# A change to a kernel

A Trainium2 kernel in Tile. Each change is traced through the code before it is run; then its result is given, and at the end why.

## The inputs

The reference program's inputs, by name, type and shape:

~~~text
x: float32 [4, 512, 128, 64]
L0_conv_ln_attn_g: float32 [8192]
L0_conv_ln_attn_b: float32 [8192]
L0_conv_ln_freq_g: float32 [8192]
L0_conv_ln_freq_b: float32 [8192]
L0_conv_ln_time_g: float32 [8192]
L0_conv_ln_time_b: float32 [8192]
L0_conv_Wk: float32 [8192, 64]
L0_conv_Wv: float32 [8192, 64]
L0_conv_Wr: float32 [8192, 64]
L0_conv_Wo: float32 [64, 8192]
L0_conv_w_decay: float32 [64]
L0_conv_freq_W: float32 [64, 64, 3]
L0_conv_freq_b: float32 [64]
L0_conv_time_W: float32 [8192, 1, 3]
L0_conv_time_b: float32 [8192]
L0_conv_time_ln_g: float32 [8192]
L0_conv_time_ln_b: float32 [8192]
L0_conv_ffn_W1: float32 [64, 256]
L0_conv_ffn_b1: float32 [256]
L0_conv_ffn_W2: float32 [256, 64]
L0_conv_ffn_b2: float32 [64]
L1_conv_w_real: float32 [64, 128, 128]
L1_conv_w_imag: float32 [64, 128, 128]
~~~

## The kernel

This version passes the check below. Parts that the changes do not touch are left out, as marked.

~~~python
from contextlib import ExitStack, nullcontext
import numpy as np
import concourse.bass as bass
import concourse.tile as tile
from concourse import mybir
from concourse.masks import make_identity
from concourse._compat import with_exitstack
F32 = mybir.dt.float32
AF = mybir.ActivationFunctionType
ALU = mybir.AluOpType
PSUM = bass.MemoryType.PSUM
DRAM = bass.MemoryType.DRAM
P = 128
T = 512
NF = 128
H = 64
D = NF * H
NCH = D // P
SL = 512
NS = D // SL
NPR = NCH // 2
NT = T // P
S = 64
FF = 4 * H
M = 128
KMA = 25
HALO = KMA // 2
TURN = 16
MODES = np.concatenate([np.arange(0, M, 4), np.arange(2, M, 4), np.arange(1, M, 2)])
IMAG = np.roll(MODES, H)
HALVES = np.arange(D).reshape(-1, 2, 2, 2, H)
HALVES[:, 1] = HALVES[:, 1, :, ::-1].copy()
HALVES = HALVES.reshape(D)
EPS = 1e-5
G1, B1, G2, B2, G3, B3, TB, G4, B4, W0, W1, W2 = range(12)
@with_exitstack
def conv_seq_kernel(
    ctx: ExitStack,
    tc: tile.TileContext,
    x: bass.AP,
# ... lines 41 to 50 left out
    fb2: bass.AP,
    wri: bass.AP,
    dftv: bass.AP,
    dftd: bass.AP,
    dfte: bass.AP,
    idfte: bass.AP,
    idfto: bass.AP,
    avg: bass.AP,
    avgh: bass.AP,
    out: bass.AP,
):
    B = x.shape[0]
    dram = ctx.enter_context(tc.tile_pool(name="dram", bufs=1, space=DRAM))
    x4 = [dram.tile([T, D], F32, tag=f"x4_{b}", name=f"x4_{b}") for b in range(B)]
    after = layer0(tc, dram, x, xt, vecs, wkvr, wo, wdec, wconv, fbias, w1, fb1, w2, fb2, x4)
    layer1(tc, x4, wri, dftv, dftd, dfte, idfte, idfto, avg, avgh, out, after)
@with_exitstack
def layer0(ctx, tc, dram, x, xt, vecs, wkvr, wo, wdec, wconv, fbias, w1, fb1, w2, fb2, x4):
    nc = tc.nc
    B = x.shape[0]
    x2d = [dram.tile([NCH, P, T], F32, tag=f"x2_{b}", name=f"x2_{b}") for b in range(B)]
    tod = [dram.tile([NCH, P, T], F32, tag=f"to_{b}", name=f"to_{b}") for b in range(B)]
    cgd = dram.tile([NCH, 2, P], F32, tag="cgd", name="cgd")
    decay = ctx.enter_context(tc.tile_pool(name="decay", bufs=1))
    fr = ctx.enter_context(tc.tile_pool(name="fr", bufs=3))
    wxp = ctx.enter_context(tc.tile_pool(name="wxp", bufs=2))
    const = ctx.enter_context(tc.tile_pool(name="const", bufs=1))
    bk = ctx.enter_context(tc.tile_pool(name="bk", bufs=2))
    rowp = ctx.enter_context(tc.tile_pool(name="rowp", bufs=1))
    tiny = ctx.enter_context(tc.tile_pool(name="tiny", bufs=2))
    ps_a = ctx.enter_context(tc.tile_pool(name="ps_a", bufs=1, space=PSUM))
    ps_c = ctx.enter_context(tc.tile_pool(name="ps_c", bufs=1, space=PSUM))
    ps_s = ctx.enter_context(tc.tile_pool(name="ps_s", bufs=1, space=PSUM))
    ps_m = ctx.enter_context(tc.tile_pool(name="ps_m", bufs=1, space=PSUM))
    ps_p = ctx.enter_context(tc.tile_pool(name="ps_p", bufs=1, space=PSUM))
    def two(pool, tag):
        return pool.tile([P, 2, SL], F32, tag=tag, name=tag)
    ident = const.tile([P, P], F32, name="ident")
    make_identity(nc, ident)
    mhalf = const.tile([P, NT], F32, name="mhalf")
    nc.gpsimd.memset(mhalf, -0.5)
    ones = const.tile([P, 32], F32, name="ones")
    nc.gpsimd.memset(ones, 1.0)
    pick = const.tile([P, 2], F32, name="pick")
    nc.gpsimd.memset(pick, 0.0)
    for q in range(4):
        nc.gpsimd.memset(pick[32 * q : 32 * q + 1, q % 2 : q % 2 + 1], 1.0 / D)
    onesd = const.tile([P, 1], F32, name="onesd")
    nc.gpsimd.memset(onesd, 1.0 / D)
    def load(name, src):
        t = const.tile(list(src.shape), F32, name=name)
        nc.scalar.dma_start(t, src)
        return t
    vec = load("vec", vecs)
# ... lines 105 to 111 left out
    sel = fr.tile([P, 2, 2, S], F32, name="sel", bufs=1)
# ... lines 113 to 117 left out
    decb = decay.tile([P, T], F32, name="decb")
    nc.vector.tensor_copy(decb, dec.to_broadcast([P, T]))
    cgs = [fr.tile([P, P], F32, name=f"cg{k}", bufs=1) for k in range(3)]
    for cg in cgs:
        nc.gpsimd.memset(cg, 0.0)
    at_one = const.tile([P, 2], F32, name="at_one")
    nc.vector.tensor_reduce(at_one[:, 0:1], ident.rearrange("p (q k) -> p q k", k=32)[:, :, 1], mybir.AxisListType.X, ALU.add)
    nc.vector.tensor_scalar(at_one[:, 1:2], at_one[:, 0:1], -1.0, 1.0, ALU.mult, ALU.add)
    cbias = const.tile([P, NCH], F32, name="cbias")
    tb_all = vec[:, TB, :]
    fix = vec[:, G3 : B3 + 1, :].rearrange("p k c -> p c k")
    AHEAD = 14
    halves = [slice(0, H), slice(H, P)]
    def neighbours(q, c):
        return (c - 1, q), (c + 1, 1 - q)
    def rows_of(q, d):
        return 1 - q if d < 0 else q
    def prepare():
        both = rowp.tile([P, SL], F32, tag="rg", name="both")[:, 0:P].rearrange("p (k c) -> p k c", k=2)
        pcs = two(ps_c, "c"), two(ps_m, "m")
        for k, v in ((0, G2), (1, B2)):
            for r in range(2):
                for q in range(2):
                    j = r if q == 0 else 1 - r
                    o, src = pcs[r][:, k, 0:NCH], vec[:, v, :]
                    at = slice(2 * q + j, NCH, 4)
                    nc.tensor.matmul(
                        o[:, at], lhsT=wc_sb[:, q, 0:P], rhs=src[:, at], start=q == 0, stop=True,
                        skip_group_check=True,
                    )
                for q in range(2):
                    j = r if q == 0 else 1 - r
                    for d, n in neighbours(q, 0):
                        first, last = 2 * q + j, 2 * q + j + NCH - 4
                        first, last = first + 4 * (first + d < 0), last - 4 * (last + d >= NCH)
                        qn = (first + d) // 2 % 2
                        rs = halves[rows_of(qn, d)]
                        nc.tensor.matmul(
                            pcs[r][halves[n], k, first : last + 1 : 4], lhsT=wc_sb[rs, qn, P:],
                            rhs=vec[rs, v, first + d : last + d + 1 : 4], start=False, stop=True,
                            skip_group_check=True,
                        )
        for r in range(2):
            for q in range(2):
                at = slice(2 * q + (r if q == 0 else 1 - r), NCH, 4)
                nc.vector.tensor_scalar_mul(both[:, 0, at], pcs[r][:, 0, at], -1.0)
                nc.vector.tensor_scalar(both[:, 1, at], pcs[r][:, 1, at], fb_sb, None, ALU.add)
# ... lines 165 to 167 left out
        cgt = rowp.tile([P, SL], F32, tag="state", name="cgt")[:, 0:P]
# ... lines 169 to 171 left out
        t012 = rowp.tile([P, SL], F32, tag="rg", name="t012")[:, 0 : 3 * NCH].rearrange("p (k c) -> p k c", k=3)
# ... lines 173 to 183 left out
    sums = {}
    def rsqrt(rs, var):
        nc.gpsimd.tensor_scalar(rs, var, EPS, None, ALU.add)
        nc.gpsimd.tensor_tensor(rs, rs, mhalf, ALU.pow)
    def cols(name):
        return tiny.tile([P, NT], F32, tag=name, name=name)
    def spread(ps, col):
        for t in range(NT):
            nc.tensor.matmul(
                ps[:, t * P : (t + 1) * P], lhsT=col[:, t : t + 1].to_broadcast([P, P]), rhs=ident,
                start=True, stop=True,
            )
    def add_up(st, i, pair, squares, first, last):
        for j in range(2):
            for k, src in ((0, pair), (1, squares)):
                q = 2 * j + k
                nc.tensor.matmul(
                    st[32 * q : 32 * q + 32, :], lhsT=ones, rhs=src[:, j, :],
                    start=first, stop=last,
                )
    def finish(st, bank, tag):
        s_sb = rowp.tile([P, SL], F32, tag="s", name="s_sb")
        nc.scalar.copy(s_sb, st)
        yield CHAIN
        pm = bank()
# ... lines 209 to 213 left out
        me = tiny.tile([P, NT, 2], F32, tag=f"me{tag}", name="me")
        nc.vector.tensor_copy(me.rearrange("p t k -> p (t k)"), pm[:, 0 : 2 * NT])
        return me[:, :, 0], me[:, :, 1]
    def moments(mean, square, tag):
        var, rs, mrs = cols(f"var{tag}"), cols(f"rs{tag}"), cols(f"mrs{tag}")
        nc.vector.tensor_tensor(var, mean, mean, ALU.mult)
        nc.vector.tensor_tensor(var, square, var, ALU.subtract)
        rsqrt(rs, var)
        nc.vector.tensor_tensor(mrs, mean, rs, ALU.mult)
        return rs, mrs
    def rows(bank, a, b, names):
        both = rowp.tile([P, 2, SL], F32, tag=names, name=names)
        for k, col in enumerate((a, b)):
            pb = bank()
            spread(pb, col)
            nc.scalar.copy(both[:, k, :], pb)
            yield CHAIN
        return both[:, 0, :], both[:, 1, :]
    def pair_of(row):
        return row.unsqueeze(1).to_broadcast([P, 2, SL])
    def load_x(b, i):
        xp = fr.tile([P, 2, SL], F32, tag="xp", name="xp")
        nc.sync.dma_start(xp, xt[b, 2 * i : 2 * i + 2].rearrange("c p t -> p c t"))
        return xp
    def spare(tag, n):
        if tag in ("wk", "wx"):
            return wxp.tile([P, 2, n], F32, tag=tag, name=tag, bufs=2 if tag == "wk" else 3)
        return fr.tile([P, 2, n], F32, tag=tag, name=tag, bufs=4 if tag == "z" else 3)
    def c_bank():
        return two(ps_c, "c")
    def of_a():
        return two(ps_a, "a")[:, 0, :]
    def of_p():
        return ps_p.tile([P, SL], F32, tag="p", name="p")
# ... lines 248 to 261 left out
    after = {"sync": []}
    def project(b):
        pa = two(ps_m, "m") if b == 1 else two(ps_a, "a")
        held[0] = b == 1
        if b == 0:
            psum_w = ps_p.tile([P, SL], F32, tag="p", name="psum_w")
        stt = rowp.tile([P, NT, NS, 6], F32, tag="stt", name="stt")
        def token_major(i, xk):
            s, h = i // 2, i % 2 * 2
            nc.sync.dma_start(
                xk, x[b, h * P : (h + 2) * P, s * SL : (s + 1) * SL].rearrange("(t p) d -> p t d", p=P)
            )
            return xk
        def statistics(i, xk):
            s, h = i // 2, i % 2 * 2
            for t in range(2):
                stats = nc.vector.bn_stats(stt[:, h + t, s, :], xk[:, t, :])
                if b > 1:
                    tc.keep_in_program_order(stats)
        def weights(i):
            if i < NPR:
                w = spare("wx", SL).rearrange("p k n -> p (k n)").rearrange("p (c s) -> p c s", c=4)
                nc.sync.dma_start(w, wkvr[2 * i : 2 * i + 4, :, 0 : 4 * S].rearrange("c p s -> p c s"))
                for k in range(2):
                    ws[i + k] = w[:, 2 * k : 2 * k + 2, :]
        def scale_weights(i, wq, pinned=False):
            for j in range(2):
                w = wq[:, j, 0 : 3 * S]
                scaled = nc.vector.tensor_scalar_mul(w, w, vec[:, G1, 2 * i + j : 2 * i + j + 1])
                if pinned:
                    tc.keep_in_program_order(scaled)
        ws, xps, xks = {}, {}, {}
# ... lines 294 to 343 left out
        kvrg = rowp.tile([P, 2, SL], F32, tag="kvrg", name="kvrg")
# ... lines 345 to 347 left out
    def scan(b):
        kvrg, stt, *left = projected.pop(b)
        bank = of_p if b == 1 else of_a
# ... lines 351 to 353 left out
        mv = tiny.tile([P, NT, 2], F32, tag="mv", name="mv")
# ... lines 355 to 361 left out
        if b == 0:
            psum_w, = left
            w_sb = rowp.tile([P, SL], F32, tag="rg", name="w_sb")
            nc.vector.tensor_copy(w_sb[0 : S + 2, 0 : 4 * S + 3], psum_w[0 : S + 2, 0 : 4 * S + 3])
            twice = rowp.tile([P, SL], F32, tag="state", name="twice")
# ... lines 367 to 380 left out
            gw = sums["gw"] = const.tile([P, 3], F32, name="gw")
            bw = sums["bw"] = const.tile([P, 3], F32, name="bw")
# ... lines 383 to 385 left out
            qo = sums["qo"] = const.tile([P, S + 1], F32, name="qo")
# ... lines 387 to 408 left out
        rg = rowp.tile([P, SL], F32, tag="rg", name="rg")
# ... lines 410 to 414 left out
        state = rowp.tile([P, SL], F32, tag="state", name="state")
        nc.vector.tensor_tensor_scan(state, decb, kv[:, 0, :], 0.0, ALU.mult, ALU.add)
        rst = rowp.tile([P, SL], F32, tag="rst", name="rst", bufs=2)
# ... lines 418 to 421 left out
        hs = rowp.tile([P, SL], F32, tag="rg", name="hs")
# ... lines 423 to 437 left out
    def attend_and_convolve(b):
# ... lines 439 to 441 left out
        if not whole:
            nc.vector.tensor_scalar(mb, mb, at_one[:, 1:2], at_one[:, 0:1], ALU.mult, ALU.add)
        x1s, zs, ws, waiting = {}, {}, {}, {}
        def attend(i):
            xp = load_x(b, i)
            wo_sb = fr.tile([P, P], F32, tag="wo", name="wo_sb")
# ... lines 448 to 454 left out
            x1 = x1s[i] = fr.tile([P, 2, SL], F32, tag="x1", name="x1")
            nc.vector.tensor_tensor(x1, at, xp, ALU.add)
            z = fr.tile([P, 2, SL], F32, tag="z", name="z", bufs=4)
# ... lines 458 to 462 left out
        def scaled(i):
            for j in range(2 * (not whole)):
                at = H * (j ^ i % 2)
                nc.sync.dma_start(cgs[i % 3][at : at + 2, :], cgd[2 * i + j])
            wcs = fr.tile([P, 2, P + H], F32, tag="wcs", name="wcs")
            for j in range(2):
                c = 2 * i + j
                ws[c] = wcs[:, j, :]
                nc.scalar.mul(wcs[:, j, :], wc_sb[:, i % 2, :], vec[:, G2, c : c + 1])
        def convolve(i):
            cv = c_bank() if i % 2 or held[0] else two(ps_m, "m")
            for j in range(2 * (not whole)):
                rs = halves[j ^ i % 2]
                for hs in halves:
                    nc.tensor.matmul(
                        cv[hs, j, :], lhsT=cgs[i % 3][rs, hs], rhs=mb[rs, :], start=True, stop=False
                    )
            def own(start):
                for j in range(2):
                    c = 2 * i + j
                    nc.tensor.matmul(cv[:, j, :], lhsT=ws[c][:, 0:P], rhs=zs[c], start=start, stop=True, skip_group_check=whole)
# ... lines 484 to 508 left out
            sq2 = bk.tile([P, 2, SL], F32, tag="sq", name="sq2")
# ... lines 510 to 516 left out
        for i in range(NPR + 3):
# ... lines 518 to 529 left out
            if i == 3:
                st = ps_s.tile([P, SL], F32, tag="s", name="st")
                free_s[0] = False
            if i > 2:
                add_up(st, i - 3, *waiting.pop(i - 3), i == 3, i == NPR + 2)
                yield 1.0
            if b == 0 and i >= NPR and i < NPR + 2:
# ... lines 537 to 540 left out
    def fetch(tag, src, b, i):
        t = bk.tile([P, 2, SL], F32, tag=tag, name=tag, bufs=3 if tag == "kx" else 2)
        last_fetch[0] = nc.sync.dma_start(t, src[b][2 * i : 2 * i + 2].rearrange("c p t -> p c t"))
        return t
    def normed(b, i, x2, xr, rb, mb, pinned=False):
        nc.sync.dma_start(x2, x2d[b][2 * i : 2 * i + 2].rearrange("c p t -> p c t"))
        first = nc.vector.tensor_tensor(xr, x2, pair_of(rb), ALU.mult)
        if pinned:
            tc.keep_in_program_order(first)
        nc.vector.tensor_tensor(xr, xr, pair_of(mb), ALU.subtract)
    def tapped(b, i, xr, to, pinned=False):
        for j in range(2):
            c = slice(2 * i + j, 2 * i + j + 1)
# ... lines 554 to 564 left out
        nc.gpsimd.dma_start(tod[b][cc].rearrange("c p t -> p c t"), to)
    def convolve_ahead(b, bank):
        rb, mb = yield from rows(bank, *carried[b], "rm3")
        ahead[b] = rb, mb
        for i in range(AHEAD):
            xr = spare("x1", SL)
            normed(b, i, xr, xr, rb, mb, True)
            yield
            tapped(b, i, xr, spare("z", SL), True)
            yield
    def convolve_time(b):
        bank = of_a if b == B - 1 else of_p
# ... lines 577 to 585 left out
        for k in range(n + 2):
            while waiting and waiting[0][0] == k - 2:
                add_up(st, 0, *waiting.pop(0)[1:], added == 0, added == NPR - 1)
                added += 1
            if k < n:
                if b == B - 1:
                    x2, xr, to, sq = spare("xp", SL), spare("x1", SL), spare("z", SL), two(bk, "sq")
                else:
                    x2 = bk.tile([P, 2, SL], F32, tag="kx", name="x2", bufs=3)
                    xr, to = two(bk, "kd"), bk.tile([P, 2, SL], F32, tag="k3", name="to", bufs=3)
                    sq = bk.tile([P, 2, SL], F32, tag="sq4", name="sq4", bufs=2)
                normed(b, made + k, x2, xr, rb, mb, made > 0 and k < 4)
                tapped(b, made + k, xr, to)
                nc.scalar.activation(sq, to, AF.Square)
                waiting.append((k, to, sq))
                i = k * made // n
                if i != (k + 1) * made // n:
                    to = fetch("kh", tod, b, i)
                    sq = bk.tile([P, 2, SL], F32, tag="mid", name="sq5", bufs=4)
                    nc.scalar.activation(sq, to, AF.Square)
                    waiting.append((k, to, sq))
            yield 7.0 * (NPR + 2) / (n + 2)
        mean, sq = yield from finish(st, bank, 4)
# ... lines 609 to 611 left out
    def residual(b, i):
        rb, mb = scale[b]
        x2 = fetch("kx", x2d, b, i)
        to = fetch("kh", tod, b, i)
        d = two(bk, "kd")
        nc.vector.tensor_tensor(d, to, pair_of(rb), ALU.mult)
        nc.vector.tensor_tensor(d, d, pair_of(mb), ALU.subtract)
        return x2, d
    def add_residual(b, i, x2, d):
        x3 = spare("z", SL) if b == B - 1 and i < 2 else bk.tile([P, 2, SL], F32, tag="k3", name="x3", bufs=3)
        for j in range(2):
            c = slice(2 * i + j, 2 * i + j + 1)
            tc.keep_in_program_order(nc.scalar.activation(
                d[:, j, :], d[:, j, :], AF.Identity, bias=vec[:, B4, c], scale=vec[:, G4, c]
            ))
        nc.vector.tensor_tensor(x3, d, x2, ALU.add)
        return x3
    def open_feed(b):
        last = b == B - 1
        scale[b] = yield from rows(of_a if last else of_p, *causal.pop(b), "rm3" if last else "rm4")
        opened[b] = {}
        for i in range(2):
            opened[b][i] = add_residual(b, i, *residual(b, i))
            yield CHAIN
    def feed_forward(b):
# ... lines 637 to 639 left out
        turn = [0]
# ... lines 641 to 643 left out
        def unit():
            turn[0] ^= 1
            return two(ps_m, "m") if turn[0] else c_bank()
        def widen(i, q):
# ... lines 648 to 655 left out
            mid = mids[i, q] = bk.tile([P, 2, SL], F32, tag="mid", name="mid", bufs=4)
# ... lines 657 to 659 left out
        def narrow(i, q):
            if q == 0:
                sums2[i] = of_p(), ps_s.tile([P, SL], F32, tag="s", name="pb")
# ... lines 663 to 669 left out
            if q < 3:
                return
            x3 = x3s.pop(i)
            if lag > 1:
                pair = spare("wx", SL)
                x4s[i] = [pair[:, j, :] for j in range(2)]
            else:
                x4s[i] = [bk.tile([P, SL], F32, tag="x4t", name="x4t", bufs=3) for _ in range(2)]
            for j, pa in enumerate(sums2.pop(i)):
                summed = nc.vector.scalar_tensor_tensor(x4s[i][j], pa, fb2_sb, x3[:, j, :], ALU.add, ALU.add)
            if i == NPR - 3:
                after["vector"] = summed.ins
        def store(i):
            pt = unit()
            for j, x4t in enumerate(x4s.pop(i)):
                for t in range(NT):
                    nc.tensor.transpose(pt[:, j, t * P : (t + 1) * P], x4t[:, t * P : (t + 1) * P], ident)
            s = i // 2
            if i % 2 == 0:
                obs[s] = bk.tile([P, NT, SL], F32, tag="ob", name="ob")
            o = obs[s][:, :, i % 2 * 2 * P : (i % 2 + 1) * 2 * P].rearrange("p t (j w) -> p j t w", j=2)
            pt = pt.rearrange("p j (t w) -> p j t w", t=NT)
            if i % 2:
                for h in range(2):
                    nc.scalar.copy(o[:, :, :, halves[1 - h]], pt[:, :, :, halves[h]])
                nc.gpsimd.dma_start(
                    x4[b][:, s * SL : (s + 1) * SL].rearrange("(t p) d -> p t d", p=P), obs.pop(s)
                )
            else:
                nc.scalar.copy(o, pt)
        early = None
        done = 0.0
# ... lines 702 to 704 left out
        for i in range(NPR + lag):
            if i >= lag:
                store(i - lag)
            for q in range(4):
                done += quarter
                if i < NPR:
# ... lines 711 to 714 left out
                    if i + 2 < NPR and q == 1:
                        coming = residual(b, i + 2)
                        if b == B - 1 and i % 4 == 2:
                            after["sync"].append(last_fetch[0].ins)
                    if i + 2 < NPR and q == 3:
                        x3s[i + 2] = add_residual(b, i + 2, *coming)
# ... lines 721 to 724 left out
                if q == 3 or narrowly:
                    yield done
                    done = 0.0
        feeding[0] = False
    CHAIN = 6.0
    BLOCKED = -1.0
    def run(b, stages):
        for stage, share in stages:
            for weight in stage(b):
                if weight == CHAIN or stage is attend_and_convolve:
                    narrowly.add((stage, b))
                elif weight != BLOCKED:
                    narrowly.discard((stage, b))
                yield BLOCKED if weight == BLOCKED else weight * share / whole[stage]
            narrowly.discard((stage, b))
    def in_turn(leads, *pairs):
        at, running = [0.0, 0.0], [None, None]
        def step(k):
            n = int(at[k])
            b, *stages = pairs[n][k]
            if running[k] is None:
                first = stages[0][0]
                if first in needed and b not in needed[first]:
                    return False
                running[k] = run(b, stages)
            share = next(running[k], None)
            if share == BLOCKED:
                return False
            if share is None:
                running[k] = None
# ... lines 755 to 757 left out
            return True
        while min(at) < len(pairs):
            n = int(at[0])
            lead = leads[n] + (leads[n + 1] - leads[n]) * (at[0] - n) if n < len(pairs) else 0.0
            k = 1 if at[1] < at[0] + lead else 0
            if at[k] >= len(pairs) or not step(k):
                step(1 - k)
    def nothing(b):
        yield 1.0
    J, Z, A, C, O, F = project, scan, attend_and_convolve, convolve_time, open_feed, feed_forward
# ... lines 768 to 774 left out
        for _ in project(0):
# ... lines 776 to 790 left out
def layer1(ctx, tc, x4, wri, dftv, dftd, dfte, idfte, idfto, avg, avgh, out, after):
    nc = tc.nc
    B = len(x4)
    CG = 4
    G = 2
    dft = ctx.enter_context(tc.tile_pool(name="dft", bufs=1))
    slabs = ctx.enter_context(tc.tile_pool(name="slabs", bufs=2))
    io = ctx.enter_context(tc.tile_pool(name="io", bufs=2))
    const = ctx.enter_context(tc.tile_pool(name="const1", bufs=1))
    spec = ctx.enter_context(tc.tile_pool(name="spec", bufs=1))
    ps = ctx.enter_context(tc.tile_pool(name="ps", bufs=4, space=PSUM))
    def load(pool, eng, name, src):
        t = pool.tile(list(src.shape), F32, name=name)
        eng.dma_start(t, src)
        return t
    dftv_sb = load(dft, nc.sync, "dftv_sb", dftv)
    dftd_sb = load(dft, nc.sync, "dftd_sb", dftd)
    dfte_sb = load(dft, nc.sync, "dfte_sb", dfte)
    idfte_sb = load(const, nc.scalar, "idfte_sb", idfte)
    idfto_sb = load(const, nc.scalar, "idfto_sb", idfto)
    avg_sb = load(const, nc.scalar, "avg_sb", avg)
    avgh_sb = load(const, nc.scalar, "avgh_sb", avgh)
    def bank(tag):
        return ps.tile([P, SL], F32, tag=tag, name=tag)
    def by_c(row):
        return row.rearrange("p (a c l) -> p a l c", c=H, l=2)
    def by_n(row):
        return row.rearrange("p (a l c) -> p a l c", c=H, l=2)
    def evacuate(i, dst, src):
        if i % 2:
            nc.scalar.copy(dst, src)
        else:
            nc.vector.tensor_copy(dst, src)
    def slab(b, s):
        xin = slabs.tile([P, NT, SL], F32, tag="big", name="xin", bufs=5)
        nc.sync.dma_start(
            xin, x4[b][:, s * SL : (s + 1) * SL].rearrange("(c p) d -> p c d", p=P)
        )
        return xin
    def shifted_slab(b, s):
        xin = slabs.tile([P, NT, SL], F32, tag="big", name="xin", bufs=5)
        c = slice(s * SL, (s + 1) * SL)
        nc.sync.dma_start(xin[TURN:P, 0, :], x4[b][0 : P - TURN, c])
        nc.sync.dma_start(xin[0:TURN, 0, :], x4[b][T - TURN : T, c])
        nc.sync.dma_start(xin[:, 1:NT, :], x4[b][P - TURN : T - TURN, c].rearrange("(c p) d -> p c d", p=P))
        return xin
    def behind(b, s, ins):
        return tc.issue_after(ins) if b == 0 and s < 5 else nullcontext()
    def transform(b, xf):
        for g in range(NS // 2):
            edge = io.tile([P, SL], F32, tag="edge", name="edge")
            uv, ev, pf = [], [], []
            for k in range(2):
                s = 2 * g + k
                c = slice(s * SL, (s + 1) * SL)
                with behind(b, s, after["sync"][min(s, 4) + 2]):
                    xin = shifted_slab(b, s)
                ends = xin[0 : 2 * TURN, 0, :]
                if k == 0:
                    first = ends
                with behind(b, s, after["scalar"]):
                    for q in (32,) if k == 0 else (H, H + 32):
                        nc.scalar.copy(edge[q : q + 2 * TURN, :], ends)
                u = io.tile([P, 2, SL], F32, tag="uv0", name="u")
                v = slabs.tile([P, 2, SL], F32, tag="uv1", name="v")
                with behind(b, s, after["vector"]):
                    nc.vector.tensor_tensor(v, xin[:, 0:2, :], xin[:, 2:4, :], ALU.subtract)
                nc.vector.tensor_tensor(u, xin[:, 0:2, :], xin[:, 2:4, :], ALU.add)
                t = io.tile([P, 2, SL], F32, tag="ev", name="ev")
                for i, op in enumerate((ALU.add, ALU.subtract)):
                    nc.vector.tensor_tensor(t[:, i, :], u[:, 0, :], u[:, 1, :], op)
                uv.append(v)
                ev.append(t)
                pf.append([bank("ab"[g % 2]), bank("ab"[g % 2])])
            for k in range(2):
                for i in range(2):
                    for r in range(2):
                        h = 1 - r
                        nc.tensor.matmul(
                            pf[k][r][h * H : (h + 1) * H, :], lhsT=dftd_sb[:, i, r, :], rhs=uv[k][:, i, :],
                            start=(i == 0), stop=False,
                        )
            for k in range(2):
                for i in range(2):
                    for r in range(2):
                        q = r * H + i * H // 2
                        nc.tensor.matmul(
                            pf[k][r][q : q + H // 2, :], lhsT=dftv_sb[:, i, r, :], rhs=ev[k][:, i, :],
                            start=True, stop=False,
                        )
            for k in range(2):
                for r in range(2):
                    at = slice(k * H + 32 * r, k * H + 32 * r + 2 * TURN)
                    for h in range(2):
                        hs = slice(h * H, (h + 1) * H)
                        nc.tensor.matmul(
                            pf[k][r][hs, :], lhsT=dfte_sb[at, hs], rhs=edge[at, :] if k + r else first,
                            start=False, stop=True,
                        )
            for k in range(2):
                s = 2 * g + k
                for r in range(2):
                    nc.scalar.copy(by_c(xf[:, r, s * SL : (s + 1) * SL]), by_n(pf[k][r]))
    def mix(xf):
        xc = xf.rearrange("p b r (a c l) -> p b r a c l", c=H, l=2)
        for g in range(H // CG):
            w = slabs.tile([P, CG, 2, 2, M], F32, tag="big", name="w", bufs=5)
            nc.sync.dma_start(w, wri[:, g * CG : (g + 1) * CG, :, :, :])
            w4 = w[:, :, 1, 0, :].rearrange("p c (n i m) -> p c n i m", n=2, i=2)[:, :, :, 0, :]
            for t in (w4, w[:, :, 1, 1, 0:H]):
                nc.gpsimd.tensor_scalar(t, t, -1.0, 0.0, ALU.mult, ALU.add)
            for q in range(CG // 2):
                c0 = g * CG + 2 * q
                py = [bank("b"), bank("b")]
                for r in range(2):
                    for j in range(2):
                        o = py[r][:, j * G * NF : (j + 1) * G * NF]
                        nc.tensor.matmul(
                            o, lhsT=w[:, 2 * q + j, 0, r, :], rhs=xc[:, :, 0, :, c0 + j, :], start=True,
                            stop=False,
                        )
                        nc.tensor.matmul(
                            o, lhsT=w[:, 2 * q + j, 1, r, :], rhs=xc[:, :, 1, :, c0 + j, :],
                            start=False, stop=True,
                        )
                for r in range(2):
                    for b in range(G):
                        evacuate(
                            b,
                            xc[:, b, r, :, c0 : c0 + 2, :],
                            py[r].rearrange("p (c b a l) -> p b a c l", c=2, b=G, l=2)[:, b],
                        )
    def invert(b, xf):
        halves = {}
        def waves(s):
            c = slice(s * SL, (s + 1) * SL)
            ev, od = [bank("a"), bank("a")], [bank("a"), bank("a")]
            for h in range(2):
                hs = slice(h * H, (h + 1) * H)
                nc.tensor.matmul(ev[h], lhsT=idfte_sb[hs, :], rhs=xf[hs, 0, c], start=True, stop=True)
            for i in range(2):
                nc.tensor.matmul(od[i], lhsT=idfto_sb[:, i, :], rhs=xf[:, 1, c], start=True, stop=True)
            even = io.tile([P, 2, SL], F32, tag="ev", name="even")
            two = io.tile([P, SL], F32, tag="even", name="two")
            nc.scalar.copy(two, ev[1])
            halves[s] = []
            for i, op in enumerate((ALU.add, ALU.subtract)):
                nc.vector.tensor_tensor(even[:, i, :], ev[0], two, op)
            for i in range(2):
                pm = (slabs if i else io).tile([P, 2, SL], F32, tag=f"uv{i}", name="pm")
                for k, op in enumerate((ALU.add, ALU.subtract)):
                    nc.vector.tensor_tensor(pm[:, k, :], even[:, i, :], od[i], op)
                halves[s].append(pm)
        def trends(s):
            c = slice(s * SL, (s + 1) * SL)
            xin = slab(b, s)
            halo = io.tile([P, SL], F32, tag="edge", name="halo")
            for j in range(NT):
                at = 32 * j
                if j > 0:
                    nc.sync.dma_start(halo[at : at + HALO, :], x4[b][j * P - HALO : j * P, c])
                    at += HALO
                if j + 1 < NT:
                    nc.sync.dma_start(halo[at : at + HALO, :], x4[b][(j + 1) * P : (j + 1) * P + HALO, c])
            po = [bank("b") for _ in range(NT)]
            for j in range(NT):
                nc.tensor.matmul(po[j], lhsT=avg_sb[:, j, :], rhs=xin[:, j, :], start=True, stop=False)
            for j in range(NT):
                at = slice(32 * j, 32 * j + (HALO if j in (0, NT - 1) else 2 * HALO))
                nc.tensor.matmul(po[j], lhsT=avgh_sb[at, :], rhs=halo[at, :], start=False, stop=True)
            pm = halves.pop(s)
            for j in range(NT):
                nc.vector.tensor_tensor(by_n(xin[:, j, :]), by_n(po[j]), by_c(pm[j % 2][:, j // 2, :]), ALU.add)
            nc.gpsimd.dma_start(out[b, :, c].rearrange("(c p) d -> p c d", p=P), xin)
        for s in range(NS + 1):
            if s < NS:
                waves(s)
            if s > 0:
                trends(s - 1)
    with tc.manual_schedule(engines={nc.tensor.engine}):
        for b0 in range(0, B, G):
            xf = spec.tile([P, G, 2, D], F32, tag="xf", name="xf")
            for b in range(G):
                transform(b0 + b, xf[:, b, :, :])
            mix(xf)
            for b in range(G):
                invert(b0 + b, xf[:, b, :, :])
def _constants():
    a = np.zeros((T, T))
    for t in range(T):
        for s in range(t - HALO, t + KMA - HALO):
            a[t, min(max(s, 0), T - 1)] += 1.0 / KMA
    around = np.zeros((T, T))
    for t in range(T):
        for s in range(t - HALO, t + KMA - HALO):
            around[t, s % T] += 1.0 / KMA
    k, n = MODES, np.arange(T)
    angle = 2.0 * np.pi * ((k[:, None] * n[None, :]) % T) / T
    waves = np.stack([np.cos(angle), -np.sin(angle)])
    dft = waves @ (np.eye(T) - around)
    at = np.concatenate([np.arange(T - TURN, T), np.arange(TURN)])
    edge = (waves @ (around - a))[:, :, at]
    dfte = np.stack([edge[0].T, np.roll(edge[1], H, axis=0).T])
    dft = np.roll(dft, TURN, axis=2)
    weight = np.where(k == 0, 1.0, 2.0)[:, None] / T
    idft = waves * weight
    idft[1, k == 0] = 0.0
    q = H // 2
    idfte = np.concatenate([idft[r, i : i + q, :P] for i in (0, q) for r in range(2)])
    idfto = np.concatenate([idft[r, H:, : T // 2] for r in range(2)])
    tiles = [slice(i * P, (i + 1) * P) for i in range(NT)]
    avg = np.stack([a[s, s].T for s in tiles], axis=1)
    avgh = np.zeros((NT, 32, P))
    for j, s in enumerate(tiles):
        at = [t for t in range(s.start - HALO, s.start) if t >= 0]
        at += [t for t in range(s.stop, s.stop + HALO) if t < T]
        avgh[j, : len(at)] = a[s][:, at].T
    c = {
        "dftv": dft[:, :H, :P].reshape(2, 2, H // 2, P).transpose(3, 1, 0, 2),
        "dftd": dft[:, H:, : T // 2].reshape(2, H, 2, P).transpose(3, 2, 0, 1),
        "dfte": np.concatenate([dfte.reshape(2 * 32, M)] * 2),
        "idfte": idfte,
        "idfto": idfto.reshape(M, 2, P),
        "avg": avg,
        "avgh": avgh.reshape(P, P),
    }
    return {n: v.astype(np.float32) for n, v in c.items()}
def _inputs(x, i):
    def cols(v):
        return v[HALVES].reshape(NCH, P).T
    time_w = i["time_W"].reshape(D, 3)
    vecs = [i[n] for n in ("ln_attn_g", "ln_attn_b", "ln_freq_g", "ln_freq_b", "ln_time_g")]
    vecs += [i[n] for n in ("ln_time_b", "time_b", "time_ln_g", "time_ln_b")]
    vecs += [time_w[:, k] for k in range(3)]
    wkvr = [i["Wk"], i["Wv"], i["Wr"], i["Wo"].T, i["ln_attn_g"][:, None], i["ln_attn_b"][:, None]]
    wo = i["Wo"][:, HALVES].reshape(S, NPR, 2, P).transpose(2, 0, 1, 3)
    taps = i["freq_W"].transpose(2, 1, 0)
    wconv = np.zeros((P, 2, 3 * H), np.float32)
    for q in range(2):
        for a in range(2):
            sa = slice((a ^ q) * H, (a ^ q) * H + H)
            for b in range(2):
                wconv[sa, q, (b ^ q) * H : (b ^ q) * H + H] = taps[a - b + 1]
            wconv[sa, q, 2 * H :] = taps[2 - 2 * a]
    planes = []
    for rows, parts in ((MODES, ("w_real", "w_imag")), (IMAG, ("w_imag", "w_real"))):
        w = [i[n][:, rows][..., MODES] for n in parts]
        planes += [[v[..., q : q + H // 2] for q in (0, H // 2) for v in w], [v[..., H:] for v in w]]
    wri = np.stack([np.concatenate(p, axis=2) for p in planes], axis=2)
    b = x.shape[0]
    a = {
        "x": x.reshape(b, T, D),
        "xt": x.reshape(b, T, D).transpose(0, 2, 1)[:, HALVES].reshape(b, NCH, P, T),
        "vecs": np.stack([cols(v) for v in vecs], axis=1),
        "wkvr": np.concatenate(wkvr, axis=1)[HALVES].reshape(NCH, P, 4 * S + 2),
        "wo": wo.reshape(P, NPR, P),
        "wdec": np.concatenate([i["w_decay"]] * 2)[:, None],
        "wconv": wconv,
        "fbias": np.concatenate([i["freq_b"]] * 2)[:, None],
        "w1": np.concatenate([i["ffn_W1"]] * 2, axis=0),
        "fb1": np.concatenate([i["ffn_b1"].reshape(4, H).T] * 2),
        "w2": np.concatenate([i["ffn_W2"].reshape(4, H, H).transpose(1, 0, 2)] * 2),
        "fb2": np.concatenate([i["ffn_b2"]] * 2)[:, None],
        "wri": wri.reshape(H, M, 2, 2, M).transpose(1, 0, 2, 3, 4),
        **_constants(),
    }
    return {n: np.ascontiguousarray(v) for n, v in a.items()}
def kernel(**inputs):
    import concourse.bacc as _bacc
    from concourse.bass_utils import run_bass_kernel_spmd as _run
    given = {n.split("_conv_", 1)[-1]: np.asarray(v) for n, v in inputs.items()}
    x = given.pop("x")
    arrays = _inputs(x, given)
    nc = _bacc.Bacc("TRN2", target_bir_lowering=False, num_devices=1)
    args = [nc.dram_tensor(f"in_{n}", v.shape, F32, kind="ExternalInput").ap() for n, v in arrays.items()]
    args.append(nc.dram_tensor("out_0", (x.shape[0], T, D), F32, kind="ExternalOutput").ap())
    with tile.TileContext(nc) as tc:
        conv_seq_kernel(tc, *args)
    r = _run(nc, [{f"in_{n}": v for n, v in arrays.items()}], core_ids=[0])
    return r.results[0]["out_0"].reshape(x.shape)
~~~

## The check

Each version is built for the chip and then run in the instruction-level simulator with its race detector on. The run must end, and the outputs must be finite and agree with the reference within bounds. A version can fail by a data race, a semaphore race, a deadlock, NaN or inf, wrong values, a read of memory that it has not written, or a refusal by the build. The simulator fills memory that was never written with NaN and refuses most reads of bytes that still belong to an earlier tile. Tile gives a tile its slot at its first write; tiles of one tag take their slots in the order in which the code first writes them, while other ready work may be reordered; a deadlock over slots is found when the kernel is built. The race detector takes semaphore waits and drains, with what follows from them, as order. Queue order serves between TensorE's matmuls and transposes, except in the row-tile case below; on another engine it does not order a compute instruction's write after an earlier compute instruction's read, whatever the distance. It also counts as data races, when nothing orders them, two engines on one PSUM bank and 32-partition quadrant, reads included; two matmuls from different row tiles of one tiling mode into one bank and quadrant; and two Pool instructions in which different Q7 cores both read or both write the same 16 partitions, the cores being counted from each operand's start partition. A wait on an engine's compute instruction covers its earlier compute instructions. Most reads of SBUF or PSUM bytes last written under another tensor's name are refused, padding included.

## Change 1, to the kernel above

~~~diff
--- before.py
+++ after.py
@@ -27,7 +27,6 @@
 HALO = KMA // 2
 TURN = 16
 MODES = np.concatenate([np.arange(0, M, 4), np.arange(2, M, 4), np.arange(1, M, 2)])
-IMAG = np.roll(MODES, H)
 HALVES = np.arange(D).reshape(-1, 2, 2, 2, H)
 HALVES[:, 1] = HALVES[:, 1, :, ::-1].copy()
 HALVES = HALVES.reshape(D)
@@ -798,7 +797,7 @@
     io = ctx.enter_context(tc.tile_pool(name="io", bufs=2))
     const = ctx.enter_context(tc.tile_pool(name="const1", bufs=1))
     spec = ctx.enter_context(tc.tile_pool(name="spec", bufs=1))
-    ps = ctx.enter_context(tc.tile_pool(name="ps", bufs=4, space=PSUM))
+    ps = ctx.enter_context(tc.tile_pool(name="ps", bufs=2, space=PSUM))
     def load(pool, eng, name, src):
         t = pool.tile(list(src.shape), F32, name=name)
         eng.dma_start(t, src)
@@ -810,17 +809,12 @@
     idfto_sb = load(const, nc.scalar, "idfto_sb", idfto)
     avg_sb = load(const, nc.scalar, "avg_sb", avg)
     avgh_sb = load(const, nc.scalar, "avgh_sb", avgh)
-    def bank(tag):
-        return ps.tile([P, SL], F32, tag=tag, name=tag)
+    def banks(tag):
+        return ps.tile([P, 2, SL], F32, tag=tag, name=tag)
     def by_c(row):
         return row.rearrange("p (a c l) -> p a l c", c=H, l=2)
     def by_n(row):
         return row.rearrange("p (a l c) -> p a l c", c=H, l=2)
-    def evacuate(i, dst, src):
-        if i % 2:
-            nc.scalar.copy(dst, src)
-        else:
-            nc.vector.tensor_copy(dst, src)
     def slab(b, s):
         xin = slabs.tile([P, NT, SL], F32, tag="big", name="xin", bufs=5)
         nc.sync.dma_start(
@@ -861,13 +855,13 @@
                     nc.vector.tensor_tensor(t[:, i, :], u[:, 0, :], u[:, 1, :], op)
                 uv.append(v)
                 ev.append(t)
-                pf.append([bank("ab"[g % 2]), bank("ab"[g % 2])])
+                pf.append(banks("ab"[g % 2]))
             for k in range(2):
                 for i in range(2):
                     for r in range(2):
                         h = 1 - r
                         nc.tensor.matmul(
-                            pf[k][r][h * H : (h + 1) * H, :], lhsT=dftd_sb[:, i, r, :], rhs=uv[k][:, i, :],
+                            pf[k][h * H : (h + 1) * H, r, :], lhsT=dftd_sb[:, i, r, :], rhs=uv[k][:, i, :],
                             start=(i == 0), stop=False,
                         )
             for k in range(2):
@@ -875,7 +869,7 @@
                     for r in range(2):
                         q = r * H + i * H // 2
                         nc.tensor.matmul(
-                            pf[k][r][q : q + H // 2, :], lhsT=dftv_sb[:, i, r, :], rhs=ev[k][:, i, :],
+                            pf[k][q : q + H // 2, r, :], lhsT=dftv_sb[:, i, r, :], rhs=ev[k][:, i, :],
                             start=True, stop=False,
                         )
             for k in range(2):
@@ -884,62 +878,96 @@
                     for h in range(2):
                         hs = slice(h * H, (h + 1) * H)
                         nc.tensor.matmul(
-                            pf[k][r][hs, :], lhsT=dfte_sb[at, hs], rhs=edge[at, :] if k + r else first,
+                            pf[k][hs, r, :], lhsT=dfte_sb[at, hs], rhs=edge[at, :] if k + r else first,
                             start=False, stop=True,
                         )
             for k in range(2):
                 s = 2 * g + k
-                for r in range(2):
-                    nc.scalar.copy(by_c(xf[:, r, s * SL : (s + 1) * SL]), by_n(pf[k][r]))
+                c = slice(s * SL, (s + 1) * SL)
+                nc.scalar.copy(by_c(xf[:, 0, c]), by_n(pf[k][:, 0, :]))
+                for h in range(2):
+                    rows, turned = slice(h * H, (h + 1) * H), slice((1 - h) * H, (2 - h) * H)
+                    nc.scalar.copy(by_c(xf[rows, 1, c]), by_n(pf[k][turned, 1, :]))
     def mix(xf):
-        xc = xf.rearrange("p b r (a c l) -> p b r a c l", c=H, l=2)
-        for g in range(H // CG):
-            w = slabs.tile([P, CG, 2, 2, M], F32, tag="big", name="w", bufs=5)
-            nc.sync.dma_start(w, wri[:, g * CG : (g + 1) * CG, :, :, :])
-            w4 = w[:, :, 1, 0, :].rearrange("p c (n i m) -> p c n i m", n=2, i=2)[:, :, :, 0, :]
-            for t in (w4, w[:, :, 1, 1, 0:H]):
-                nc.gpsimd.tensor_scalar(t, t, -1.0, 0.0, ALU.mult, ALU.add)
-            for q in range(CG // 2):
-                c0 = g * CG + 2 * q
-                py = [bank("b"), bank("b")]
-                for r in range(2):
-                    for j in range(2):
-                        o = py[r][:, j * G * NF : (j + 1) * G * NF]
+        NG = H // CG
+        xc = xf.rearrange("p r b (a c l) -> p r (b a) c l", c=H, l=2)
+        ws, ds, turns = {}, {}, {}
+        def by_a(block):
+            return block.rearrange("p k (c a l) -> p a (k c) l", c=2, l=2)
+        def channels(g):
+            return slice(g * CG, (g + 1) * CG)
+        def load_weights(g):
+            w = ws[g] = slabs.tile([P, 4, CG, M], F32, tag="big", name="w", bufs=5)
+            nc.sync.dma_start(w[:, 0:2], wri[:, g])
+            nc.gpsimd.tensor_tensor(w[:, 2], w[:, 0], w[:, 1], ALU.subtract)
+            nc.gpsimd.tensor_tensor(w[:, 3], w[:, 0], w[:, 1], ALU.add)
+        def differ(g):
+            d = ds[g] = slabs.tile([P, CG, G * NF // 2, 2], F32, tag="uv1", name="d")
+            c = channels(g)
+            nc.vector.tensor_tensor(d.rearrange("p c a l -> p a c l"), xc[:, 0, :, c, :], xc[:, 1, :, c, :], ALU.subtract)
+        def common(g):
+            w, d = ws[g], ds.pop(g)
+            pk = banks("a")
+            for c in range(CG):
+                nc.tensor.matmul(
+                    pk[:, c // 2, c % 2 * G * NF : (c % 2 + 1) * G * NF], lhsT=w[:, 1, c, :], rhs=d[:, c], start=True, stop=True
+                )
+            first = io.tile([P, 2, SL], F32, tag="uv0", name="first")
+            other = io.tile([P, 2, SL], F32, tag="ev", name="other")
+            q = H // 2
+            for at in range(4):
+                nc.scalar.copy(first[at * q : (at + 1) * q], pk[at // 2 * q : (at // 2 + 1) * q])
+            nc.scalar.copy(other[0:H], pk[H:P])
+            nc.vector.tensor_copy(other[H:P], pk[H:P])
+            turns[g] = first, other
+        def own(g):
+            w = ws.pop(g)
+            q = H // 2
+            parts = (((0, 0), (1, 0), (0, 1), (1, 1)), ((0, 2), (0, 3), (1, 2), (1, 3)))
+            py = [banks("b"), banks("b")]
+            for k in range(2):
+                for c in range(CG):
+                    for at, (r, m) in enumerate(parts[k]):
                         nc.tensor.matmul(
-                            o, lhsT=w[:, 2 * q + j, 0, r, :], rhs=xc[:, :, 0, :, c0 + j, :], start=True,
-                            stop=False,
+                            py[k][at * q : (at + 1) * q, c // 2, c % 2 * G * NF : (c % 2 + 1) * G * NF],
+                            lhsT=w[:, 2 + r, c, m * q : (m + 1) * q], rhs=xc[:, r, :, g * CG + c, :],
+                            start=True, stop=True,
                         )
-                        nc.tensor.matmul(
-                            o, lhsT=w[:, 2 * q + j, 1, r, :], rhs=xc[:, :, 1, :, c0 + j, :],
-                            start=False, stop=True,
-                        )
-                for r in range(2):
-                    for b in range(G):
-                        evacuate(
-                            b,
-                            xc[:, b, r, :, c0 : c0 + 2, :],
-                            py[r].rearrange("p (c b a l) -> p b a c l", c=2, b=G, l=2)[:, b],
-                        )
+            for k, turn in enumerate(turns.pop(g)):
+                nc.vector.tensor_tensor(xc[:, k, :, channels(g), :], by_a(py[k]), by_a(turn), ALU.add)
+        for g in range(3):
+            load_weights(g)
+        differ(0)
+        common(0)
+        differ(1)
+        for g in range(NG):
+            if g + 3 < NG:
+                load_weights(g + 3)
+            if g + 1 < NG:
+                common(g + 1)
+            if g + 2 < NG:
+                differ(g + 2)
+            own(g)
     def invert(b, xf):
         halves = {}
         def waves(s):
             c = slice(s * SL, (s + 1) * SL)
-            ev, od = [bank("a"), bank("a")], [bank("a"), bank("a")]
+            ev, od = banks("a"), banks("a")
             for h in range(2):
                 hs = slice(h * H, (h + 1) * H)
-                nc.tensor.matmul(ev[h], lhsT=idfte_sb[hs, :], rhs=xf[hs, 0, c], start=True, stop=True)
+                nc.tensor.matmul(ev[:, h, :], lhsT=idfte_sb[hs, :], rhs=xf[hs, 0, c], start=True, stop=True)
             for i in range(2):
-                nc.tensor.matmul(od[i], lhsT=idfto_sb[:, i, :], rhs=xf[:, 1, c], start=True, stop=True)
+                nc.tensor.matmul(od[:, i, :], lhsT=idfto_sb[:, i, :], rhs=xf[:, 1, c], start=True, stop=True)
             even = io.tile([P, 2, SL], F32, tag="ev", name="even")
             two = io.tile([P, SL], F32, tag="even", name="two")
-            nc.scalar.copy(two, ev[1])
+            nc.scalar.copy(two, ev[:, 1, :])
             halves[s] = []
             for i, op in enumerate((ALU.add, ALU.subtract)):
-                nc.vector.tensor_tensor(even[:, i, :], ev[0], two, op)
+                nc.vector.tensor_tensor(even[:, i, :], ev[:, 0, :], two, op)
             for i in range(2):
                 pm = (slabs if i else io).tile([P, 2, SL], F32, tag=f"uv{i}", name="pm")
                 for k, op in enumerate((ALU.add, ALU.subtract)):
-                    nc.vector.tensor_tensor(pm[:, k, :], even[:, i, :], od[i], op)
+                    nc.vector.tensor_tensor(pm[:, k, :], even[:, i, :], od[:, i, :], op)
                 halves[s].append(pm)
         def trends(s):
             c = slice(s * SL, (s + 1) * SL)
@@ -952,7 +980,8 @@
                     at += HALO
                 if j + 1 < NT:
                     nc.sync.dma_start(halo[at : at + HALO, :], x4[b][(j + 1) * P : (j + 1) * P + HALO, c])
-            po = [bank("b") for _ in range(NT)]
+            pairs = [banks("b"), banks("b")]
+            po = [pairs[j // 2][:, j % 2, :] for j in range(NT)]
             for j in range(NT):
                 nc.tensor.matmul(po[j], lhsT=avg_sb[:, j, :], rhs=xin[:, j, :], start=True, stop=False)
             for j in range(NT):
@@ -969,12 +998,12 @@
                 trends(s - 1)
     with tc.manual_schedule(engines={nc.tensor.engine}):
         for b0 in range(0, B, G):
-            xf = spec.tile([P, G, 2, D], F32, tag="xf", name="xf")
+            xf = spec.tile([P, 2, G, D], F32, tag="xf", name="xf")
             for b in range(G):
-                transform(b0 + b, xf[:, b, :, :])
+                transform(b0 + b, xf[:, :, b, :])
             mix(xf)
             for b in range(G):
-                invert(b0 + b, xf[:, b, :, :])
+                invert(b0 + b, xf[:, :, b, :])
 def _constants():
     a = np.zeros((T, T))
     for t in range(T):
@@ -1032,11 +1061,7 @@
             for b in range(2):
                 wconv[sa, q, (b ^ q) * H : (b ^ q) * H + H] = taps[a - b + 1]
             wconv[sa, q, 2 * H :] = taps[2 - 2 * a]
-    planes = []
-    for rows, parts in ((MODES, ("w_real", "w_imag")), (IMAG, ("w_imag", "w_real"))):
-        w = [i[n][:, rows][..., MODES] for n in parts]
-        planes += [[v[..., q : q + H // 2] for q in (0, H // 2) for v in w], [v[..., H:] for v in w]]
-    wri = np.stack([np.concatenate(p, axis=2) for p in planes], axis=2)
+    wri = np.stack([i[n][:, MODES][..., MODES] for n in ("w_real", "w_imag")], axis=1)
     b = x.shape[0]
     a = {
         "x": x.reshape(b, T, D),
@@ -1051,7 +1076,7 @@
         "fb1": np.concatenate([i["ffn_b1"].reshape(4, H).T] * 2),
         "w2": np.concatenate([i["ffn_W2"].reshape(4, H, H).transpose(1, 0, 2)] * 2),
         "fb2": np.concatenate([i["ffn_b2"]] * 2)[:, None],
-        "wri": wri.reshape(H, M, 2, 2, M).transpose(1, 0, 2, 3, 4),
+        "wri": wri.reshape(H // 4, 4, 2, M, M).transpose(3, 0, 2, 1, 4),
         **_constants(),
     }
     return {n: np.ascontiguousarray(v) for n, v in a.items()}
~~~

### Trace

1. Hunks, in order.
- `IMAG` removed: host only.
- `ps` goes from `bufs=4` to `bufs=2`; `bank` becomes `banks`, a `[P, 2, SL]` tile of two banks; tags "a", "b".
- `evacuate` removed.
- `transform`: `pf[k]` is one two-bank tile indexed `[rows, r, :]`; plane 1 is evacuated in two ScalarE copies with the partition halves swapped.
- `mix` rewritten: `w` `[P, 4, CG, M]` on "big", two Pool `tensor_tensor`; `d` on "uv1"; `pk` on "a"; `first` on "uv0", `other` on "ev"; two `py` on "b".
- `invert`: `ev`, `od`, `pairs` as two-bank tiles.
- `xf` becomes `[P, 2, G, D]`; `wri` becomes `[M, 16, 2, 4, M]`.
None of the changed lines falls in a part left out.

2. Space. PSUM: 2 tags × 2 slots × 2 banks = 8 banks, as before (2 × 4 × 1). `w` is 4·4·128·4 = 8192 B, the size of `xin`. `d` is 4·128·2·4 = 4096 B, the size of `v`. `first` and `other` are 4096 B, the sizes of their tags. Nothing grows.

3. `transform` banks. The second index picks the bank. Bank r: `dftd` writes half `1 - r` with start at i = 0, `dftv` starts quadrants `r*64 + i*32`, so starts fall on different quadrants. Edge matmuls use row tile `k*64 + 32r`: 0, 32, 64, 96 into four different banks. The Trainium skill, "PSUM — Partial Sum Buffer", forbids different row tiles in one bank at once; here each row tile has its own bank, and both h of one bank share a row tile. All evacuation is on ScalarE.

4. Row order of `xf`. Plane 0: rows 0–63 from `dftv` hold MODES[0:64], rows 64–127 from `dftd` hold MODES[64:]. Bank 1: rows 0–63 hold odd modes, rows 64–127 even modes. The swap `xf[rows] ← pf[turned]` gives plane 1 the order MODES, which is the row order of the new `wri` for both planes. The copies span 64 partitions from 0 or 64.

5. `wri` layout. The stack is `[H, 2, M, M]`; reshape `[g, c, ri, in, out]`; transpose (3,0,2,1,4) gives `[in, g, ri, c, out]`. `wri[:, g]` is `[128, 2, 4, 128]`, equal to `w[:, 0:2]`. Channel is `4g + c`, as `channels(g)` uses.

6. Arithmetic. `w2 = Wr − Wi`, `w3 = Wr + Wi`, `pk = Wi·(Xr − Xi)`. Real: `w2·Xr + pk = WrXr − WiXi`. Imaginary: `w3·Xi + pk = WrXi + WiXr`. Both are the complex product. Does the sign agree with the old code? There plane 0 columns were [Wr q0, Wi q0, Wr q32, Wi q32] on Xr, and for Xi [Wi, Wr, Wi, Wr] with `i = 0` negated: the same product.

7. Output row order. Old r = 0: [Re 0:32, Im 0:32, Re 32:64, Im 32:64]; r = 1: [Re 64:128, Im 64:128]. New `parts[0]` = (0,0), (1,0), (0,1), (1,1): the same. `parts[1]` = Re 64:96, Re 96:128, Im 64:96, Im 96:128: the same. `first` quadrants take `pk` rows 0:32, 0:32, 32:64, 32:64; `other` takes `pk[64:128]` twice. Each matches its modes.

8. Column order. `xc` is `p r (b a) c l`; b steps 8192 = 64 × 128, so the merge is regular, 128 entries. `rhs=d[:, c]` and `rhs=xc[:, r, :, ch, :]` both give 256 columns in (ba, l) order. Channel c lands in bank `c // 2`, columns `c % 2 * 256`. `by_a` yields `(k c)` = 2k + c with step 256, a = 128, l = 2: shape `[P, 128, 4, 2]`, equal to the destination. Every matmul is start and stop, so clearing bits leaves neighbouring data intact. All 128 partitions and 1024 columns of `pk`, `py`, `first`, `other` are written before being read.

9. Can two engines meet in `pk`? ScalarE reads `pk[64:128]` and `nc.vector.tensor_copy(other[H:P], pk[H:P])` reads the same banks and quadrants. Both are accesses of the one tile `pk`, and Tile orders two engines on one bank of a tile. `ev` now holds a ScalarE read of bank 1 and VectorE reads of bank 0: different banks. Closed.

10. In-place `xc`. `own(g)` overwrites plane 0 channels g after `differ(g)` and the matmuls of both k have read; all matmuls are traced before the two adds, so Tile sees write-after-read. Later groups read other channels.

11. Operands. `differ`: both SBUF inputs start at partition 0. The add has one PSUM input. Pool ops touch SBUF only, all operands from partition 0, so the same core handles the same 16 partitions in both. Patterns have three free dimensions. `own` matmuls have 128 rows and 32-column tiles at 0, 32, 64, 96: column tiles, one row tile.

12. Slots, TensorE order common(0), common(1), own(0), common(2), own(1), …
- "big" (5): at trip g live w are g..g+3, four; trip 12 loads w15, the last.
- "uv1" (2): d0, d1, then at g = 0 common(1) precedes `differ(2)`; d2 needs d0, freed by common(0). d(g+2) needs d(g), freed by common(g), earlier. d0, d1 take the slots of the last `v` tiles, whose readers precede.
- "uv0"/"ev" (2): first(g+1) is written while first(g) lives; it needs first(g−1), read by the add in own(g−1), traced earlier on VectorE. `other(g+1)` likewise; the VectorE copy comes behind that add.
- "a" (2): pk(g+1) needs pk(g−1), freed by its copies. The last transform group g = 7 uses "b"; pk0 waits only on g = 6.
- "b" (2): own(g) needs both py of own(g−1), freed by adds that need first(g−1), already made.
No cycle at g = 0, 7 or 15.

13. `invert`. waves(s) takes both "a" slots; waves(s+1) waits for `pm` ops of s. pm(s+1) needs pm(s−1), read in trends(s−1), whose matmuls precede waves(s+1) on TensorE. TensorE order waves(0), waves(1), trends(0), waves(2): waves(1) needs pm(0) written, which needs slots from `first`/`d`, released in `mix`. waves(2) needs pm(1) written, two slots suffice. `ev` h = 0, 1 use row tiles 0 and 64 into banks 0 and 1 of one tile: different banks. `avgh` row tiles 32j go to four distinct banks.

14. Forecast. Arithmetic, layouts, space and slots close. The riskiest new access is the pair of reads of `pk[H:P]` by ScalarE and VectorE, closed because both address the single tile from `pk = banks("a")`. Row-tiled writes into separate banks of one tile and partition-shifted PSUM copies are the residual risk. The version is expected to pass.

Verdict before the run: it passes the check (chance of passing: 80 in 100).

### Result

The version passed the check. It also gave the right result on a Trainium2 chip.

## Why change 1 passed

A near version failed with a data race:

~~~text
PsumBankConflict: PSUM bank conflict (core 0): PE WRITE(a_21172) and the earlier PE WRITE(a_21172) both use PSUM bank 2, partitions 0-31, and nothing orders them: the earlier instruction is PE instruction #9576 and engine PE is only synchronized with PE instructions through #9573. PSUM collision: two Tensor Engine matmuls from different row tiles (stationary operands at SBUF partitions 64 and 0, tiling mode 64x128) write the same PSUM bank quadrant (partitions 0-127 and 0-127) without ordering. The PE array runs different row tiles of one tiling mode concurrently; on trn2 this is NRT error 1004 (PSUM_COLLISION) at 4 or more fp32 columns per matmul and silently wrong sums at 1-2 columns.
[cut]
~~~

From that version to this one (the hunks that bear on the fault; one other is left out):

~~~diff
--- before.py
+++ after.py
@@ -916,14 +916,13 @@
             other = io.tile([P, 2, SL], F32, tag="ev", name="other")
             q = H // 2
-            nc.scalar.copy(first, pk)
+            for at in range(4):
+                nc.scalar.copy(first[at * q : (at + 1) * q], pk[at // 2 * q : (at // 2 + 1) * q])
             nc.scalar.copy(other[0:H], pk[H:P])
-            nc.scalar.copy(first[q:H], pk[0:q])
-            nc.scalar.copy(other[H : H + q], pk[q:H])
-            nc.vector.tensor_copy(other[H + q : P], pk[q:H])
+            nc.vector.tensor_copy(other[H:P], pk[H:P])
             turns[g] = first, other
         def own(g):
             w = ws.pop(g)
             q = H // 2
-            parts = (((0, 0), (1, 0), (0, 2), (0, 3)), ((1, 2), (1, 3), (0, 1), (1, 1)))
+            parts = (((0, 0), (1, 0), (0, 1), (1, 1)), ((0, 2), (0, 3), (1, 2), (1, 3)))
             py = [banks("b"), banks("b")]
             for k in range(2):
@@ -955,14 +954,9 @@
             c = slice(s * SL, (s + 1) * SL)
             ev, od = banks("a"), banks("a")
-            rows = [slice(0, H), slice(H, P)]
             for h in range(2):
-                nc.tensor.matmul(ev[:, h, :], lhsT=idfte_sb[rows[h], :], rhs=xf[rows[h], h, c], start=True, stop=True)
-            for k in range(2):
-                for i in range(2):
-                    r = i ^ k
-                    hs = rows[1 - r]
-                    nc.tensor.matmul(
-                        od[:, i, :], lhsT=idfto_sb[hs, i, :], rhs=xf[hs, r, c], start=k == 0, stop=k == 1
-                    )
+                hs = slice(h * H, (h + 1) * H)
+                nc.tensor.matmul(ev[:, h, :], lhsT=idfte_sb[hs, :], rhs=xf[hs, 0, c], start=True, stop=True)
+            for i in range(2):
+                nc.tensor.matmul(od[:, i, :], lhsT=idfto_sb[:, i, :], rhs=xf[:, 1, c], start=True, stop=True)
             even = io.tile([P, 2, SL], F32, tag="ev", name="even")
             two = io.tile([P, SL], F32, tag="even", name="two")
~~~

The exposed place is `waves`, where TensorE writes `ev` and `od`. The rule comes from the message and the Trainium skill, "PSUM — Partial Sum Buffer": different row tiles may not use one bank at once, and software must keep them apart.

Here `od[:, i, :]` takes one matmul with `lhsT=idfto_sb[:, i, :]`, all 128 rows, so each bank has one writer. `parts` allows this: `((0, 2), (0, 3), (1, 2), (1, 3))` puts all odd modes, real and imaginary, in plane 1.

The near version's `parts` put `(0, 2), (0, 3)` in rows 64–127 of plane 0 and `(1, 2), (1, 3)` in rows 0–63 of plane 1. It therefore summed `od` from two 64-row matmuls. With `r = i ^ k` and `hs = rows[1 - r]`, bank `i = 0` gets rows 64–127 at k = 0 and rows 0–63 at k = 1. Bank `i = 1` gets the reverse. This matches "partitions 64 and 0, tiling mode 64x128", both writes on `a_21172`. The pair is likely the two writes of `od[:, 0, :]`; the message names no line. That version on a chip: not run.

The `ev` matmuls also use row tiles 0 and 64 in both versions, but `ev[:, h, :]` gives each its own bank.

The trace in hindsight. The forecast was right. Steps 7 and 13 decided it: step 7 showed that `parts` keeps the old output row order, and step 13 put the row tiles of `ev` and `avgh` in separate banks. Step 13 never checked `od`, where the near version broke, and step 14 ranked the `pk[H:P]` reads as riskiest instead.

Step 11 is false in "Patterns have three free dimensions": that holds for `differ` and the add in `own`, while `w[:, 0]` and the `pk` slices have two.

The pass and the chip result settle step 14's doubts for this version: row tiles in separate banks of one tile, and partition-shifted PSUM copies. No step rested on left-out lines.

To carry over. When a change reorders the rows of a matmul's moving operand or splits a 128-row contraction into halves, list for each PSUM bank the start partition of every stationary operand that writes it. Two row tiles of one tiling mode in one bank and quadrant collide unless something orders them, even within one accumulation group.
